# A change to a kernel

A Trainium2 kernel in raw Bass. Each change is traced through the code before it is run; then its result is given, and at the end why.

## The inputs

The reference program's inputs, by name, type and shape:

~~~text
x: float32 [8, 256, 512]
pos_BxS: int32 [8, 256]
cond_2048: float32 [8, 512]
mask_1x1xSxS_ff0: float32 [1, 1, 256, 256]
L0_cond_ln1_w: float32 [512]
L0_cond_ln1_tw: float32 [512, 512]
L0_cond_ln2_w: float32 [512]
L0_cond_ln2_tw: float32 [512, 512]
L0_cond_Wq: float32 [512, 512]
L0_cond_Wk: float32 [64, 512]
L0_cond_Wv: float32 [64, 512]
L0_cond_Wo: float32 [512, 512]
L0_cond_Wg: float32 [2048, 512]
L0_cond_Wu: float32 [2048, 512]
L0_cond_Wd: float32 [512, 2048]
L1_cond_Wqkv: float32 [1536, 512]
L1_cond_q_bias: float32 [512]
L1_cond_v_bias: float32 [512]
L1_cond_scale_mul_log: float32 [1, 16, 1, 1]
L1_cond_Wproj: float32 [512, 512]
L1_cond_bproj: float32 [512]
L1_cond_Wada: float32 [3072, 512]
L1_cond_bada: float32 [3072]
L1_cond_Wfc1: float32 [2048, 512]
L1_cond_bfc1: float32 [2048]
L1_cond_Wfc2: float32 [512, 2048]
L1_cond_bfc2: float32 [512]
L2_cond_W_ada: float32 [1024, 512]
L2_cond_b_ada: float32 [1024]
L2_cond_Wq: float32 [512, 512]
L2_cond_Wkd: float32 [128, 512]
L2_cond_Wku: float32 [128, 128]
L2_cond_Wvu: float32 [128, 128]
L2_cond_Wo: float32 [512, 512]
L3_cond_W1: float32 [8, 64, 256]
L3_cond_b1: float32 [8, 256]
L3_cond_W2: float32 [8, 256, 64]
L3_cond_b2: float32 [8, 64]
L3_cond_emb_W: float32 [512, 1024]
L3_cond_emb_b: float32 [1024]
L3_cond_ln_g: float32 [512]
L3_cond_ln_b: float32 [512]
L3_cond_out_W: float32 [512, 512]
L3_cond_out_b: float32 [512]
~~~

## The kernel

This version passes the check below. Parts that the changes do not touch are left out, as marked.

~~~python
import math
from contextlib import ExitStack
import concourse.bass as bass
import numpy as np
from concourse import mybir
F32 = mybir.dt.float32
F32R = mybir.dt.float32r
I32 = mybir.dt.int32
ACT = mybir.ActivationFunctionType
ALU = mybir.AluOpType
AX = mybir.AxisListType.X
TOK = 2048
NB = 4
ADA_TILES = 48
COLS = {}
def _cols():
    at = 0
    for name, n in (("ln1_w", 4), ("ln2_w", 4), ("bada1", 24), ("bproj", 4), ("q_bias", 4), ("bfc1", 16),
                    ("bfc2", 4), ("bada2", 8), ("emb_b", 8), ("ln_g", 4), ("ln_b", 4), ("out_b", 4),
                    ("b1", 16), ("b2", 4), ("sml", 4), ("invf", 1), ("head", 4)):
        COLS[name] = at
        at += n
    return at
NCOL = _cols()
UNIT = 2048
class Queue:
    def __init__(self, sem):
        self.sem, self.n, self.items, self.seen = sem, 0, [], {}
    def wait(self, *tokens):
        for t in tokens:
            if t is None:
                continue
            if isinstance(t, list):
                self.wait(*t)
                continue
            sem, value = t
            if self.seen.get(id(sem), 0) < value:
                self.seen[id(sem)] = value
                self.items.append((None, sem, value))
    def __call__(self, fn, *tokens):
        self.wait(*tokens)
        self.n += 1
        self.items.append((fn, self.sem, 1))
        return (self.sem, self.n)
    def quiet(self, fn, *tokens):
        self.wait(*tokens)
        self.items.append((fn, None, 0))
    def dma(self, fn, sem, count, *tokens):
        self.wait(*tokens)
        self.items.append((fn, sem, 16))
        return (sem, 16 * count)
    def run(self, eng):
        for fn, sem, value in self.items:
            if fn is None:
                eng.wait_ge(sem, value)
            else:
                ins = fn(eng)
                if sem is not None:
                    ins.then_inc(sem, value)
class Ring:
    def __init__(self, bufs):
        self.bufs, self.free, self.at = bufs, [[] for _ in bufs], 0
    def take(self):
        n = len(self.bufs)
        idle = [i for i in range(n) if self.free[(self.at + i) % n] is not None]
        assert idle, "all in use"
        k = (self.at + idle[0]) % n
        self.at = (k + 1) % n
        free, self.free[k] = self.free[k], None
        return k, self.bufs[k], free
def halves(ap):
    return ap.rearrange("p (b s) -> p b s", b=2)
def program(nc, xT, pos, condT, biasd, cols, vbrow, consts, tab2, wpack, adaw, out):
    ctx = ExitStack()
    with ctx:
        def sb(name, shape, dt=F32, st=ctx):
            return st.enter_context(nc.sbuf_tensor(name, shape, dt))
        def sem(name):
            return ctx.enter_context(nc.semaphore(name))
        P, A, D, G, S = (Queue(sem(n)) for n in ("s_pe", "s_act", "s_dve", "s_pool", "s_sp"))
        X = sb("X", [128, 4, TOK])
        W = sb("W", [128, 4, 2, UNIT], F32R)
        ST = sb("ST", [128, 2, 512])
        T = sb("T", [128, 2, 512])
        MEAN = sb("MEAN", [128, 512])
        RSTD = sb("RSTD", [128, 512])
        FB = sb("FB", [128, 3, 512])
        ident = sb("ident", [128, 128])
        ones = sb("ones", [128, 128])
        CV = sb("CV", [128, NCOL])
        ADA = sb("ADA", [128, ADA_TILES, 8])
        CT = sb("CT", [128, 2, 4, 8])
        SM = sb("SM", [128, 4])
        NM = sb("NM", [128, 4, 12])
# ... lines 95 to 97 left out
        banks = [ctx.enter_context(nc.psum_tensor(f"B{i}", [128, 512], F32)) for i in range(8)]
        SP = Ring(banks[0:4])
        TP = DP = Ring(banks[4:8])
        F = Ring([FB[:, i, :] for i in range(3)])
        NMR = Ring([NM[:, i, :] for i in range(4)])
        def col(name, i=0):
            return CV[:, COLS[name] + i:COLS[name] + i + 1]
        s_c, s_x, s_o = sem("s_c"), sem("s_x"), sem("s_o")
        nconst = [0]
        def const(dst, src):
            nconst[0] += 1
            return S.dma(lambda e: e.dma_start(dst, src), s_c, nconst[0])
        const(ident[:, :], consts[0])
        const(CV[:, :], cols)
        T_CONST = const(CT[:, 0, :, :], condT)
# ... lines 113 to 118 left out
        T_ONES = G(lambda e: e.memset(ones[:, :], 1.0))
        T_SILU = A(lambda e: e.activation(CT[:, 1, :, :], CT[:, 0, :, :], ACT.Silu), T_CONST)
# ... lines 121 to 126 left out
        def stage_load(src):
            k, buf, free = stage.take()
            st_n[k] += 1
            return k, buf, S.dma(lambda e: e.dma_start(buf, src), s_st[k], st_n[k], *free)
        def load(u, pieces=4):
            s = u % 4
            for p in range(pieces):
                k, buf, t = stage_load(wpack[:, u * UNIT + 512 * p:u * UNIT + 512 * p + 512])
                hi, lo = (W[:, s, i, 512 * p:512 * p + 512] for i in (0, 1))
                th = G(lambda e, hi=hi, buf=buf: e.tensor_scalar(hi, buf, 1.0, 0.0, ALU.mult, ALU.add), t, wfree[s])
                tl = G(lambda e, hi=hi, lo=lo, buf=buf: e.tensor_tensor(lo, buf, hi.bitcast(F32), ALU.subtract), th)
                stage.free[k] = [tl]
            wready[u] = tl
        def wv(u, off, k, n, c0, c1):
            a = off + k * n
            return tuple(W[:, u % 4, i, a + c0:a + c1] for i in (0, 1))
        ada_tok = {}
        def ada(j):
# ... lines 145 to 165 left out
        def product(bank, parts, x_w_ready, n=512, closes=True):
            P.wait(*x_w_ready)
            last = len(parts) - 1
            for i, (w, x) in enumerate(parts):
                P.quiet(lambda e, w=w, x=x, i=i: e.matmul(bank, w[0], x[0], start=(i == 0), stop=False))
                P.quiet(lambda e, w=w, x=x: e.matmul(bank, w[0], x[1], start=False, stop=False))
                fn = lambda e, w=w, x=x, i=i: e.matmul(bank, w[1], x[0], start=False, stop=(i == last))
                if i < last:
                    P.quiet(fn)
            return P(fn)
        def split(hi, lo, src, ready, ehi=None, elo=None):
            if ehi is A:
                th = A(lambda e: e.activation(hi, src, ACT.Copy), *ready)
            else:
                th = D(lambda e: e.tensor_copy(hi, src), *ready)
            q = elo or D
            tl = q(lambda e: e.tensor_tensor(lo, src, hi.bitcast(F32), ALU.subtract), th, *ready)
            return [th, tl]
        norm_free = {"T0": [], "T1": [], "MEAN": [], "RSTD": [], "R4": []}
        def total(ready):
            k, bank, free = DP.take()
            tp = P(lambda e: e.matmul(bank[:, :], ones[:, :], T[:, 0, :], start=True, stop=True), *ready, *free)
            return k, bank, tp
        def norm_stats(src, ready, centred, eps):
            nf = norm_free
# ... lines 191 to 239 left out
        def norm_final(src, hdst, n, scale_j, shift_j, free, toks, act=None):
            tr, tm = norm_free["stats"]
            for c in range(4):
# ... lines 243 to 269 left out
                yield
        def run(steps):
            for _ in steps:
                pass
        def xs(n):
            return lambda c: X[:, c, 512 * n:512 * n + 512]
        xready = [[xload[n]] for n in range(NB)]
        def attention(L, u0, hfree0, prefetch, hook):
# ... lines 278 to 280 left out
            with st:
                H = sb(f"H_{L}", [128, 2, 4, 512], F32R, st)
                Q = sb(f"Q_{L}", [128, 2, 2, 512], F32R, st)
                KB = sb(f"KB_{L}", [128, 2, 2, nh, 256], F32R, st)
                CX = sb(f"CX_{L}", [128, 2, 4, 512], F32R, st)
                KH = sb(f"KH_{L}", [128, 2, 512], F32R, st)
                V = sb(f"V_{L}", [128, 2, 4, 128], F32, st)
                SS = sb(f"SS_{L}", [128, 3, nh, 256], F32, st)
                PT = sb(f"PT_{L}", [128, 2, 2, nh, 128], F32, st)
                TB = sb(f"TB_{L}", [128, 2, 512], F32, st)
                rotm = sb(f"rotm_{L}", [128, 128], F32, st) if L != 1 else None
                F4 = sb(f"F4_{L}", [128, 512], F32, st) if L == 1 else None
            CK = W[:, (u0 + 1) % 4, :, 1024:1536]
# ... lines 294 to 297 left out
            def nstats(n):
                return norm_stats(xs(n), xready[n], L > 0, eps)
            def nfinal(n):
                for c in range(4):
                    for q in (A, D):
                        q.wait(ada_tok[scale_j + c], ada_tok[shift_j + c] if shift_j is not None else None)
                hready[n] = []
                yield from norm_final(xs(n), lambda c: (H[:, 0, c, :], H[:, 1, c, :]), n, scale_j, shift_j,
                                      list(hfree), hready[n])
            run(nstats(0))
            run(nfinal(0))
            yield
            barrier = [(q.sem, q.n) for q in (P, A, D, G)]
# ... lines 311 to 330 left out
            def trig(n):
                kf, f, ff = F.take()
                npos[0] += 1
                t = S.dma(lambda e: e.dma_start(f.bitcast(I32),
                                                pos[0:1, 512 * n:512 * n + 512].broadcast_to([128, 512])),
                          s_tb, npos[0], *ff)
                kg, g, gf = F.take()
                t = D(lambda e: e.tensor_copy(g, f.bitcast(I32)), t, *gf)
                t = D(lambda e: e.tensor_scalar(g, g, col("invf"), None, ALU.mult), t)
                big = 12582912.0
                t = D(lambda e: e.tensor_scalar(f, g, 1.0 / (2 * math.pi), big, ALU.mult, ALU.add), t)
                t = D(lambda e: e.tensor_scalar(f, f, big, None, ALU.subtract), t)
                for c in TWO_PI:
                    t = D(lambda e, c=c: e.scalar_tensor_tensor(g, f, -c, g, ALU.mult, ALU.add), t)
                t1 = D(lambda e: e.tensor_scalar(f, g, PI, -PI, ALU.min, ALU.max), t)
                ts = A(lambda e: e.activation(TB[:, 1, :], f, ACT.Sin), t1, *tab["free"])
                t = D(lambda e: e.tensor_scalar(g, g, math.pi / 2, None, ALU.add), t)
                t = D(lambda e: e.tensor_scalar(f, g, PI, -2 * math.pi, ALU.is_gt, ALU.mult), t, ts)
                t = D(lambda e: e.tensor_tensor(g, g, f, ALU.add), t)
                t = D(lambda e: e.tensor_scalar(g, g, PI, -PI, ALU.min, ALU.max), t)
                tc = A(lambda e: e.activation(TB[:, 0, :], g, ACT.Sin), t)
                F.free[kf], F.free[kg] = [t, ts], [tc]
                tab["ready"] = [ts, tc]
            qslot = Ring([Q[:, i, :, :] for i in range(2)])
            vslot = Ring([V[:, i, :, :] for i in range(2)])
            kbfree = [[tz], [tz]]
            qr, vr, kr = {}, {}, [None, None]
            khfree, khr = [], [None]
            r16free = [[], []]
            hp = [(H[:, 0, c, :], H[:, 1, c, :]) for c in range(4)]
            def rope(bank, tp, kb):
                kf, f, ff = F.take()
                tf = A(lambda e: e.activation(f, bank[:, :], ACT.Copy), tp, *ff)
                DP.free[kb] = [tf]
                yield
                k2, b2, fr2 = DP.take()
                t2 = P(lambda e: e.matmul(b2[:, :], rotm[:, :], f, start=True, stop=True), tf, *fr2)
                kg, g, gf = F.take()
                if L == 0:
                    cos, sin = halves(TB[:, 0, :]), halves(TB[:, 1, :])
                else:
                    cos, sin = (TB[:, 0, 256 * x:256 * x + 256].unsqueeze(1).broadcast_to([128, 2, 256]) for x in (0, 1))
                td = D(lambda e: e.tensor_tensor(halves(g), halves(b2[:, :]), sin, ALU.mult), t2, *tab["ready"], *gf)
                DP.free[k2] = [td]
                tc = G(lambda e: e.tensor_tensor(halves(f), halves(f), cos, ALU.mult), t2, *tab["ready"])
                t = D(lambda e: e.tensor_tensor(f, f, g, ALU.add), td, tc)
                F.free[kg] = [t]
                tab["free"] = [td, tc]
                yield kf, f, t
            def unit_norm(bank, tp, kb, bias, smc, x):
                kf, f, ff = F.take()
                kg, g, gf = F.take()
                if bias is None:
                    tf = A(lambda e: e.activation(f, bank[:, :], ACT.Copy), tp, *ff)
                    tg = A(lambda e: e.activation(g, bank[:, :], ACT.Square), *gf)
                else:
                    tf = A(lambda e: e.activation(f, bank[:, :], ACT.Identity, bias=bias), tp, *ff)
                    tg = A(lambda e: e.activation(g, bank[:, :], ACT.Square, bias=bias), *gf)
                DP.free[kb] = [tf, tg]
                yield
                k2, b2, fr2 = DP.take()
                P.wait(tg, *fr2)
                for m in range(4):
                    t2 = P(lambda e, m=m: e.matmul(b2[:, 4 * m:4 * m + 4], g[:, 128 * m:128 * m + 128],
                                                   CV[:, COLS["head"]:COLS["head"] + 4], start=True, stop=True))
                r0, r1 = R16[:, x, 0, :], R16[:, x, 1, :]
                td = D(lambda e: e.tensor_scalar(r0, b2[:, 0:16], 1e-24, None, ALU.max), t2, *r16free[x])
                DP.free[k2] = [td]
                tg = G(lambda e: e.tensor_tensor(r1, r0, mhalf[:, :], ALU.pow), td, *r16free[x])
                r16free[x] = [A(lambda e: e.activation(g.rearrange("p (a d) -> p a d", d=32),
                                                       r1.unsqueeze(2).broadcast_to([128, 16, 32]), ACT.Copy), tg, t2)]
                yield
                k3, b3, fr3 = DP.take()
                P.wait(*r16free[x], *fr3)
                for m in range(4):
                    t3 = P(lambda e, m=m: e.matmul(b3[:, 128 * m:128 * m + 128],
                                                   g[:, 128 * m:128 * m + 128], ident[:, :], start=True, stop=True))
                F.free[kg] = [t3]
                t = D(lambda e: e.scalar_tensor_tensor(f, f, smc, b3[:, :], ALU.mult, ALU.mult), t3, tf, T_SM)
                DP.free[k3] = [t]
                yield kf, f, t
            def dense(n, unit, off, ncols, c0, c1):
                kb, bank, free = DP.take()
                tp = product(bank[:, :], [(wv(unit, off, c, ncols, c0, c1), hp[c]) for c in range(4)],
                             [wready[unit], *hready[n], *free])
                return kb, bank, tp
            s_kb = [sem(f"s_kb{L}{i}") for i in range(2)]
            nkb = [0, 0]
            def fill(b):
                for x in range(nh):
                    p = slice(hd * x, hd * x + hd)
                    nkb[b] += 1
                    t = S.dma(lambda e, p=p, x=x: e.dma_start(
                    KB[p, b, :, x, :].bitcast(F32), KH[p, :, 256 * b:256 * b + 256].bitcast(F32)),
                              s_kb[b], nkb[b], *kbfree[b], *khr[0])
                kr[b] = [t]
                khfree.append(t)
            def piece_q(n, t):
                kb, bank, tp = dense(n, u0, 0, 512, 128 * t, 128 * t + 128)
                if L == 1:
                    un = unit_norm(bank, tp, kb, col("q_bias", t), SM[:, t:t + 1], 0)
                    next(un)
                    yield
                    next(un)
                    yield
                    kf, f, tq = next(un)
                else:
                    ro = rope(bank, tp, kb)
                    next(ro)
                    yield
                    kf, f, tq = next(ro)
                ks, q, qf = qslot.take()
                tk = split(q[:, 0, :], q[:, 1, :], f, [tq, *qf], None, G)
                F.free[kf] = tk
                qr[n, t] = (ks, q, tk)
            def piece_k(n, t):
                if L == 1:
                    kb, bank, tp = dense(n, u0 + 1, 0, 512, 128 * t, 128 * t + 128)
                    un = unit_norm(bank, tp, kb, None, 1.0, 1)
                    next(un)
                    yield
                    next(un)
                    yield
                    kf, f, tq = next(un)
                elif L == 0:
                    kb, bank, tp = dense(n, u0 + 1, 0, 128, 0, 128)
                    ro = rope(bank, tp, kb)
                    next(ro)
                    yield
                    kf, f, tq = next(ro)
                else:
                    kb, bank, tp = dense(n, u0 + 1, 0, 128, 0, 128)
                    tk = split(CK[:, 0, :], CK[:, 1, :], bank[:, :], [tp, *ckfree], A)
                    DP.free[kb] = tk
                    ckr[0] = tk
                    yield
                    kb, bank, free = DP.take()
                    tp = product(bank[:, :], [(wv(u0 + 1, 512, 0, 128, 0, 128), (CK[:, 0, :], CK[:, 1, :]))],
                                 [*tk, *free])
                    ro = rope(bank, tp, kb)
                    next(ro)
                    yield
                    kf, f, tq = next(ro)
                khr[0] = split(KH[:, 0, :], KH[:, 1, :], f, [tq, *khfree], None, G)
                khfree.clear()
                F.free[kf] = khr[0]
            def piece_v(n, t):
                kb, bank, free = DP.take()
                vc = 64 if L == 0 else 128
                for m in range(4):
                    dst = bank[:, m * vc:m * vc + vc]
                    tk = slice(128 * m, 128 * m + 128)
                    if L == 2:
                        parts = [((CK[:, 0, tk], CK[:, 1, tk]), wv(u0 + 1, 640, 0, 128, 0, 128))]
                        tp = product(dst, parts, [*ckr[0], *free])
                        ckfree[:] = [tp]
                    else:
                        w = [wv(u0 + 1, 512, c, 64, 0, 64) if L == 0 else
                             wv(u0 + 2, 0, c, 512, 128 * t, 128 * t + 128) for c in range(4)]
                        parts = [((H[:, 0, c, tk], H[:, 1, c, tk]), w[c]) for c in range(4)]
                        tp = product(dst, parts, [wready[u0 + 1 if L == 0 else u0 + 2], *hready[n], *free])
                ks, v, vf = vslot.take()
                vs = bank[:, 0:4 * vc].rearrange("p (m d) -> p m d", m=4)
                if L == 1:
                    vb = TB[:, 1, 128 * t:128 * t + 128].unsqueeze(1).broadcast_to([128, 4, 128])
                    tv = D(lambda e: e.tensor_tensor(v, vs, vb, ALU.add), tp, ttb, *vf)
                else:
                    tv = A(lambda e: e.activation(v[:, :, 0:vc], vs, ACT.Copy), tp, *vf)
                DP.free[kb] = [tv]
                vr[n, t] = (ks, v, tv)
            ckfree, ckr = [], [None]
            sslot = Ring([SS[:, i, :, :] for i in range(3)])
            sr = {}
            sc = {0: 0.125, 1: 1.0, 2: 1.0 / math.sqrt(32.0)}[L]
            def unit(i):
                return i // 8, (i // 2) % 4, i % 2
            def keys(qt):
                return 128 if L == 2 and qt == 0 else 256
            def scores(i, qt):
                n, t, b = unit(i)
                ks, q, tq = qr[n, t]
                w = keys(qt)
                per = 512 // w
                qs = slice(256 * b + 128 * qt, 256 * b + 128 * qt + 128)
                srcs, tps, bks = [], [], []
                for j in range(nh // per):
                    kb, bank, free = SP.take()
                    bks.append(kb)
                    kk = [KB[:, b, x, per * j:per * j + per, 0:w] for x in (0, 1)]
                    tps.append(product(bank[:, :].rearrange("p (h k) -> p h k", h=per),
                                       [((q[:, 0, qs], q[:, 1, qs]), kk)], [*kr[b], *tq, *free]))
                    srcs += [bank[:, w * x:w * x + w] for x in range(per)]
                if qt == 1:
                    kbfree[b] = [tps[-1]]
                    if b == 1:
                        qslot.free[ks] = [tps[-1]]
                k3, s, sf = sslot.take()
                kn, nm, nf = NMR.take()
                if L == 0:
                    tm = D(lambda e: e.reduce_max(nm[:, 0:2], bank[:, :].rearrange("p (h k) -> p h k", h=2), AX),
                           tps[-1], *nf)
                else:
                    bias = TB[:, 0, 256 * qt:256 * qt + w] if L == 1 else TB[:, 1, 256 * qt:256 * qt + w]
                    for h in range(nh):
                        tm = D(lambda e, h=h: e.tensor_tensor_reduce(
                            out=s[:, h, 0:w], in0=srcs[h], in1=bias, scale=1.0, scalar=-3.0e38, op0=ALU.add,
                            op1=ALU.max, accum_out=nm[:, h:h + 1]), tps[h // per], ttb, *sf, *nf)
                    for kb in bks:
                        SP.free[kb] = [tm]
                tn = D(lambda e: e.tensor_scalar(nm[:, 4:4 + nh], nm[:, 0:nh], -sc, None, ALU.mult), tm)
                for h in range(nh):
                    src = srcs[h] if L == 0 else s[:, h, 0:w]
                    te = A(lambda e, h=h, src=src: e.activation(s[:, h, 0:w], src, ACT.Exp, bias=nm[:, 4 + h:5 + h],
                                                               scale=sc, accum_out=nm[:, 8 + h:9 + h]), tn, *sf)
                if L == 0:
                    for kb in bks:
                        SP.free[kb] = [te]
                return k3, s, kn, nm, te
            def normalise(i, qt, state):
                k3, s, kn, nm, te = state
                w = keys(qt)
                tr = D(lambda e: e.reciprocal(nm[:, 0:nh], nm[:, 8:8 + nh]), te)
                for h in range(nh):
                    tg = G(lambda e, h=h: e.tensor_scalar(s[:, h, 0:w], s[:, h, 0:w], nm[:, h:h + 1], 1.0,
                                                          ALU.mult, ALU.mult), tr)
                NMR.free[kn] = [tg]
                sr[i, qt] = (k3, s, tg)
            pslot = Ring([PT[:, i, :, :, :] for i in range(2)])
            pr = {}
            def turn(i, qt):
                k3, s, ts = sr[i, qt]
                kts = keys(qt) // 128
                kp, p, pf = pslot.take()
                toks = []
                per = 4 // nh
                P.wait(ts)
                for k0 in range(0, kts, per):
                    kb, bank, free = TP.take()
                    P.wait(*free)
                    for x in range(per):
                        for h in range(nh):
                            tp = P(lambda e, h=h, x=x, k0=k0, bank=bank: e.transpose(
                                bank[:, 128 * (nh * x + h):128 * (nh * x + h) + 128],
                                s[:, h, 128 * (k0 + x):128 * (k0 + x) + 128], ident[:, :]))
                    dst = p[:, k0:k0 + per, :, :].rearrange("p a h q -> p (a h q)")
                    if (k0 + (qt if nh == 2 else 0)) % 2 == 0:
                        toks.append(A(lambda e, dst=dst, bank=bank: e.activation(dst, bank[:, :], ACT.Copy), tp, *pf))
                    else:
                        toks.append(D(lambda e, dst=dst, bank=bank: e.tensor_copy(dst, bank[:, :]), tp, *pf))
                    TP.free[kb] = [toks[-1]]
                sslot.free[k3] = [tp]
                pr[i, qt] = (kp, p, toks)
            cxfree = []
            cxr = {}
            def values(i, qt):
                n, t, b = unit(i)
                kv, v, tv = vr[n, t if L == 1 else 0]
                kb, bank, free = DP.take()
                kp, p, toks = pr[i, qt]
                kts = keys(qt) // 128
                P.wait(tv, *free, *toks)
                for kt in range(kts):
                    for h in range(nh):
                        vcol = slice(0, 64) if L == 0 else slice(32 * h, 32 * h + 32)
                        tp = P(lambda e, h=h, vcol=vcol, kt=kt: e.matmul(
                            bank[hd * h:hd * h + hd, 0:128], v[:, 2 * b + kt, vcol], p[:, kt, h, :],
                            start=(kt == 0), stop=(kt == kts - 1)))
                pslot.free[kp] = [tp]
                if b == 1 and qt == 1 and (L == 1 or t == 3):
                    vslot.free[kv] = [tp]
                o = slice(256 * b + 128 * qt, 256 * b + 128 * qt + 128)
                tk = split(CX[:, 0, t, o], CX[:, 1, t, o], bank[:, 0:128], [tp, *cxfree], A)
                DP.free[kb] = tk
                cxr.setdefault(n, []).extend(tk)
            uo = u0 + (3 if L == 1 else 2)
            def outp(n, m):
                kb, bank, free = DP.take()
                tp = product(bank[:, :], [(wv(uo, 0, c, 512, 128 * m, 128 * m + 128), (CX[:, 0, c, :], CX[:, 1, c, :]))
                                          for c in range(4)], [wready[uo], *cxr[n], *free])
                xb = X[:, m, 512 * n:512 * n + 512]
                if L == 1:
                    kf, f, ff = F.take()
                    for b in range(2):
                        h = slice(256 * b, 256 * b + 256)
                        g = ADA[:, 8 + m, 2 * n + b:2 * n + b + 1]
                        t = D(lambda e, h=h, g=g: e.tensor_scalar(
                            f[:, h], bank[:, h], col("bproj", m), g, ALU.add, ALU.mult), tp, ada_tok[8 + m], *ff)
                    DP.free[kb] = [t]
                    t = G(lambda e: e.tensor_tensor(xb, xb, f, ALU.add), t)
                    F.free[kf] = [t]
                else:
                    t = D(lambda e: e.tensor_tensor(xb, xb, bank[:, :], ALU.add), tp)
                    DP.free[kb] = [t]
                xready[n] = xready[n] + [t]
                cxfree[:] = [tp]
            todo = {}
            def at(h, fn):
                todo.setdefault(h, []).append(fn)
            def steps(gen, hs):
                for h in hs[:-1]:
                    at(h, lambda: next(gen, None))
                at(hs[-1], lambda: run(gen))
            for n in range(NB):
                for t in range(4):
                    s4 = 4 * (4 * n + t) - 6
                    if s4 < -2:
                        continue
                    if L == 1:
                        steps(piece_q(n, t), [s4 - 0.5, s4, s4 + 1])
                        steps(piece_k(n, t), [s4 + 0.5, s4 + 1, s4 + 2])
                        at(s4 + 2, lambda n=n, t=t: piece_v(n, t))
                    elif L == 0:
                        steps(piece_q(n, t), [s4 - 0.5, s4])
                        if t == 0:
                            steps(piece_k(n, t), [s4 + 0.5, s4 + 1])
                            at(s4 + 2, lambda n=n, t=t: piece_v(n, t))
                    else:
                        steps(piece_q(n, t), [s4 + 0.5, s4 + 1])
                        if t == 0:
                            steps(piece_k(n, t), [s4 - 0.5, s4, s4 + 1])
                            at(s4 + 2, lambda n=n, t=t: piece_v(n, t))
                    if L == 1 or t == 0:
                        at(s4 + (2 if L == 1 else 1), lambda: fill(0))
                        at(s4 + 3, lambda: fill(1))
                if n + 1 < NB:
                    steps(nstats(n + 1), [16 * n + x for x in (1, 3, 4, 5, 6)])
                    last = 16 * n + {0: 6, 1: 8, 2: 7}[L]
                    at(last, lambda: hfree.__setitem__(slice(None), [(P.sem, P.n)]))
                    steps(nfinal(n + 1), [last, last, last + 1, last + 1])
                    if L == 0:
                        at(last + 1, lambda n=n: trig(n + 1))
                    for m in range(4):
                        at(16 * n + 16 + (m // 2) / 2, lambda n=n, m=m: outp(n, m))
            for h, units in prefetch.items():
                for u in units:
                    def pre(u=u):
                        wfree[u % 4] = (P.sem, P.n)
                        load(u)
                    at(h, pre)
            at(58, lambda: hook([(P.sem, P.n)]) if hook else None)
            if L == 0:
                trig(0)
            run(piece_q(0, 0))
            run(piece_k(0, 0))
            piece_v(0, 0)
            fill(0)
            fill(1)
            for h in range(-2, 64):
                for fn in todo.get(h - 0.5, []):
                    fn()
                if h + 2 < 64:
                    ij = divmod(h + 2, 2)
                    state = scores(*ij)
                if h >= 1:
                    values(*divmod(h - 1, 2))
                if h >= 0:
                    turn(*divmod(h, 2))
                for fn in todo.get(h, []):
                    fn()
                if h + 2 < 64:
                    normalise(*ij, state)
            values(31, 1)
            for m in range(4):
                outp(3, m)
            wfree[uo % 4] = (P.sem, P.n)
            if L == 1:
                F.bufs.pop()
                assert F.free.pop() is not None
                F.at %= 3
            yield
        def mlp(L, u0, hfree0, hook):
            st = ExitStack()
            with st:
                H = sb(f"HM_{L}", [128, NB, 2, 4, 512], F32R, st)
                GG = sb(f"GG_{L}", [128, 2, 2, 2, 512], F32R, st)
                GB = sb(f"GB_{L}", [128, 4, 8], F32, st)
            scale_j = {0: 4, 1: 20}[L]
            shift_j = {0: None, 1: 28}[L]
            hready = {}
            def norm(n):
                yield from norm_stats(xs(n), xready[n], L > 0, 1e-6)
                for c in range(4):
                    for q in (A, D):
                        q.wait(ada_tok[scale_j + c], ada_tok[shift_j + c] if shift_j is not None else None)
                hready[n] = []
                yield from norm_final(xs(n), lambda c: (H[:, n, 0, c, :], H[:, n, 1, c, :]), n,
                                      scale_j, shift_j, hfree0 if n == 0 else [], hready[n])
            run(norm(0))
            yield -1
            barrier = [(q.sem, q.n) for q in (P, A, D, G)]
            for q in (P, A, D, G, S):
                q.wait(*barrier)
            gslot = Ring([GG[:, i, :, :, :] for i in range(2)])
            gr = {}
            def units(c):
                if L == 0:
                    g = u0 + (c // 2) * 3 + (0 if c % 2 == 0 else 2)
                    return (g, 0), (u0 + (c // 2) * 3 + 1, 1024 * (c % 2))
                return (u0 + c, 0), (u0 + c, 1024)
            def done(k):
                seen = set()
                for c, n in order[k + 1:]:
                    seen |= {units(c)[0][0], units(c)[1][0]}
                c, n = order[k]
                return sorted({units(c)[0][0], units(c)[1][0]} - seen)
            def up(k):
                c, n = order[k]
                (u, _), _ = units(c)
                kg, g, gf = gslot.take()
                toks = []
                for j in range(2):
                    bks, tps = [], []
                    for x in range(2 if L == 0 else 1):
                        kb, bank, free = SP.take()
                        bks.append((kb, bank))
                        tps.append(product(bank[:, :], [
                            (wv(u, 1024 * x, kc, 256, 128 * j, 128 * j + 128), (H[:, n, 0, kc, :], H[:, n, 1, kc, :]))
                            for kc in range(4)], [wready[u], *hready[n], *free]))
                    kf, f, ff = F.take()
                    b0 = bks[0][1]
                    if L == 0:
                        b1 = bks[1][1]
                        t = A(lambda e, f=f, b0=b0: e.activation(f, b0[:, :], ACT.Silu), tps[0], *ff)
                        SP.free[bks[0][0]] = [t]
                        t = D(lambda e, f=f, b1=b1: e.tensor_tensor(f, f, b1[:, :], ALU.mult), t, tps[1])
                        SP.free[bks[1][0]] = [t]
                    else:
                        bias = col("bfc1", 2 * c + j)
                        t = A(lambda e, f=f, b0=b0, bias=bias: e.activation(f, b0[:, :], ACT.Gelu_apprx_tanh, bias=bias),
                              tps[0], *ff)
                        SP.free[bks[0][0]] = [t]
                    sp = split(g[:, 0, j, :], g[:, 1, j, :], f, [t, *gf], A)
                    F.free[kf] = sp
                    toks += sp
                gr[k] = (kg, g, toks)
            def down(k):
                c, n = order[k]
                _, (u, off) = units(c)
                kg, g, toks = gr[k]
                for m in range(4):
                    ring = (TP, DP)[m % 2]
                    kb, bank, free = ring.take()
                    tp = product(bank[:, :], [(wv(u, off, kc, 512, 128 * m, 128 * m + 128), (g[:, 0, kc, :], g[:, 1, kc, :]))
                                              for kc in range(2)], [wready[u], *toks, *free])
                    xb = X[:, m, 512 * n:512 * n + 512]
                    if L == 0:
                        t = D(lambda e, xb=xb, bank=bank: e.tensor_tensor(xb, xb, bank[:, :], ALU.add), tp,
                              *xready[n])
                    else:
                        t0 = []
                        for b in range(2):
                            h = slice(256 * b, 256 * b + 256)
                            gm = ADA[:, 12 + m, 2 * n + b:2 * n + b + 1]
                            if c == 0:
                                gb = GB[:, m, 2 * n + b:2 * n + b + 1]
                                t0 = [D(lambda e, xb=xb, h=h, gb=gb: e.tensor_scalar(
                                    xb[:, h], xb[:, h], gb, None, ALU.add), T_GB, *hready[n], *xready[n])]
                            t = D(lambda e, xb=xb, h=h, gm=gm, bank=bank: e.scalar_tensor_tensor(
                                xb[:, h], bank[:, h], gm, xb[:, h], ALU.mult, ALU.add), tp, *t0, *xready[n])
                    ring.free[kb] = [t]
                gslot.free[kg] = [tp]
                xready[n] = [t]
            if L == 1:
                for m in range(4):
                    T_GB = D(lambda e, m=m: e.tensor_scalar(GB[:, m, :], ADA[:, 12 + m, :], col("bfc2", m), None, ALU.mult),
                             ada_tok[12 + m])
            up(0)
            for k in range(32):
                if k + 1 < 32:
                    up(k + 1)
                if k < NB - 1:
                    run(norm(k + 1))
                down(k)
                for u in done(k):
                    wfree[u % 4] = (P.sem, P.n)
                if k == 29:
                    hook([(P.sem, P.n)])
                yield k
        order = [(0, 0), (1, 0), (0, 1), (1, 1), (0, 2), (0, 3), (1, 2), (1, 3)]
        order += [(c, n) for c in range(2, 8) for n in range(NB)]
        def tail(u0, hfree0):
            st = ExitStack()
            with st:
                XH = sb("XH", [128, 2, 4, 512], F32R, st)
                HH = sb("HH", [128, 2, 2, 4, 512], F32R, st)
                Z = sb("Z", [128, 2, 4, 512], F32R, st)
                Y = sb("Y", [128, 4, 512], F32, st)
            tg = []
            for c in range(4):
                s, h = ADA[:, 40 + c, :], ADA[:, 44 + c, :]
                t = D(lambda e, s=s, h=h, c=c: e.scalar_tensor_tensor(h, s, col("ln_b", c), h, ALU.mult, ALU.add),
                      ada_tok[40 + c], ada_tok[44 + c])
                tg.append(D(lambda e, s=s, c=c: e.tensor_scalar(s, s, col("ln_g", c), None, ALU.mult), t))
            xhr, xhfree, yr, yfree, zfree, zr = {}, list(hfree0), {}, [], [], {}
            hslot = Ring([HH[:, i, :, :, :] for i in range(2)])
            def xsplit(n):
                toks = []
                for c in range(4):
                    toks.append(split(XH[:, 0, c, :], XH[:, 1, c, :], xs(n)(c), [*xready[n], *xhfree], A, G))
                xhr[n] = toks
            def groups(n):
                toks = []
                hs = {}
                def first(t):
                    kh, h, hf = hslot.take()
                    ht = []
                    for m in range(4):
                        kb, bank, free = SP.take()
                        tp = product(bank[:, :], [(wv(u0, 512 * t, 0, 512, 128 * m, 128 * m + 128),
                                                   (XH[:, 0, t, :], XH[:, 1, t, :]))], [wready[u0], *xhr[n][t], *free])
                        kf, f, ff = F.take()
                        b = col("b1", 4 * t + m)
                        ta = A(lambda e, f=f, bank=bank, b=b: e.activation(f, bank[:, :], ACT.Gelu, bias=b), tp, *ff)
                        SP.free[kb] = [ta]
                        sp = split(h[:, 0, m, :], h[:, 1, m, :], f, [ta, *hf])
                        F.free[kf] = sp
                        ht += sp
                    hs[t] = (kh, h, ht)
                    if t == 3:
                        xhfree[:] = [(P.sem, P.n)]
                def second(t):
                    kh, h, ht = hs[t]
                    kb, bank, free = DP.take()
                    tp = product(bank[:, :], [(wv(u0 + 1, 512 * t, m, 128, 0, 128), (h[:, 0, m, :], h[:, 1, m, :]))
                                              for m in range(4)], [wready[u0 + 1], *ht, *free])
                    hslot.free[kh] = [tp]
                    ty = A(lambda e: e.activation(Y[:, t, :], bank[:, :], ACT.Identity, bias=col("b2", t)), tp, *yfree)
                    DP.free[kb] = [ty]
                    toks.append(ty)
                first(0)
                for t in range(4):
                    if t < 3:
                        first(t + 1)
                    second(t)
                yr[n] = toks
            def znorm(n):
                yield from norm_stats(lambda c: Y[:, c, :], yr[n], True, 1e-5)
                A.wait(*tg)
                zr[n] = []
                yield from norm_final(lambda c: Y[:, c, :], lambda c: (Z[:, 0, c, :], Z[:, 1, c, :]), n, 40, 44,
                                      list(zfree), zr[n], ACT.Silu)
                yfree[:] = zr[n]
            def last(n):
                for m in range(4):
                    kb, bank, free = TP.take()
                    tp = product(bank[:, :], [(wv(u0 + 2, 0, c, 512, 128 * m, 128 * m + 128), (Z[:, 0, c, :], Z[:, 1, c, :]))
                                              for c in range(4)], [wready[u0 + 2], *zr[n], *free])
                    xb = X[:, m, 512 * n:512 * n + 512]
                    t = D(lambda e, xb=xb, bank=bank, m=m: e.scalar_tensor_tensor(
                        xb, bank[:, :], col("out_b", m), xb, ALU.add, ALU.add), tp, *xready[n])
                    TP.free[kb] = [t]
                    nout[0] += 1
                    S.dma(lambda e, xb=xb, m=m: e.dma_start(out[:, m, 512 * n:512 * n + 512], xb), s_o, nout[0], t)
                zfree[:] = [tp]
# ... lines 885 to 891 left out
            for n in range(NB):
# ... lines 893 to 895 left out
                if n + 1 < NB:
                    groups(n + 1)
                last(n)
            S.wait((s_o, 16 * nout[0]))
            yield
        T_SM0 = D(lambda e: e.tensor_scalar(SM[:, :], CV[:, COLS["sml"]:COLS["sml"] + 4], math.log(100.0), None, ALU.min))
        T_SM = A(lambda e: e.activation(SM[:, :], SM[:, :], ACT.Exp), T_SM0)
# ... lines 903 to 911 left out
        def early(name, make):
            def hook(free):
                phases[name] = make(free)
                next(phases[name])
            return hook
        first = attention(0, 0, [], {54: [4], 56: [5]}, early("mlp0", lambda free: mlp(0, 3, free, hook_a1)))
        hook_a1 = early("att1", lambda free: attention(1, 15, free, {54: [19], 55: [20], 56: [21]}, hook_m1))
# ... lines 919 to 947 left out
        def _(eng):
            S.run(eng)
        @block.gpsimd
        def _(eng):
            G.run(eng)
        @block.scalar
        def _(eng):
            A.run(eng)
        @block.vector
        def _(eng):
            D.run(eng)
        @block.tensor
        def _(eng):
            P.run(eng)
def _last_use(L, u, k):
    if L == 0:
        g, w = divmod(u - 3, 3)
        c = 2 * g + (0 if w == 0 else 1)
    else:
        c = u - 19
    return k >= {0: 5, 1: 7}.get(c, 4 * c + 3)
PI = 3.1415925
_c1 = 6.28125
_c2 = float(np.float32(np.round((2 * math.pi - _c1) * 2 ** 19) / 2 ** 19))
_c3 = float(np.float32(2 * math.pi - _c1 - _c2))
TWO_PI = (_c1, _c2, _c3)
def _rows(w):
    k = w.shape[0] // 128
    return np.ascontiguousarray(w.reshape(k, 128, w.shape[1]).transpose(1, 0, 2).reshape(128, -1))
def _vec(v):
    return np.ascontiguousarray(v.reshape(-1, 128).T)
def kernel(**inputs):
    import concourse.bacc as bacc
# ... lines 981 to 984 left out
    def unit(*parts):
        u = np.concatenate(parts, axis=1)
        if u.shape[1] < UNIT:
            u = np.concatenate([u, np.zeros((128, UNIT - u.shape[1]), f)], axis=1)
        units.append(u)
# ... lines 990 to 1016 left out
    for e in range(8):
        t, r = divmod(e, 2)
        gw1[t, 64 * r:64 * r + 64, 256 * r:256 * r + 256] = g["L3_cond_W1"][e]
        for m in range(2):
# ... lines 1021 to 1030 left out
    cols = np.concatenate([
# ... lines 1032 to 1035 left out
        np.tile(inv, 4)[:, None], np.repeat(np.eye(4, dtype=f), 32, axis=0)], axis=1)
# ... lines 1037 to 1048 left out
    ang = np.tile(fr.astype(f), 8)[:, None].astype(f) * np.arange(256, dtype=f)[None]
# ... lines 1050 to 1062 left out
    aps = [nc.dram_tensor(f"in_{k}", a.shape, mybir.dt.from_np(a.dtype), kind="ExternalInput").ap()
           for k, a in arrays.items()]
    o = nc.dram_tensor("out_xT", (128, 4, TOK), F32, kind="ExternalOutput").ap()
    program(nc, *aps, o)
    r = run_bass_kernel_spmd(nc, [{f"in_{k}": a for k, a in arrays.items()}], core_ids=[0])
    y = r.results[0]["out_xT"]
    return np.ascontiguousarray(y.transpose(2, 1, 0)).reshape(8, 256, 512)
~~~

## The check

Each version is built for the chip and then run in the instruction-level simulator with its race detector on. The run must end, and the outputs must be finite and agree with the reference within bounds. A version can fail by a data race, a semaphore race, a deadlock, NaN or inf, wrong values, a read of memory that it has not written, or a refusal by the build. The simulator fills memory that was never written with NaN and refuses most reads of bytes that still belong to an earlier tile.

## Change 1, to the kernel above

~~~diff
--- before.py
+++ after.py
@@ -524,6 +524,11 @@
                     kbfree[b] = [tps[-1]]
                     if b == 1:
                         qslot.free[ks] = [tps[-1]]
+                return srcs, tps, bks, bank
+            def softmax(i, qt, state):
+                srcs, tps, bks, bank = state
+                w = keys(qt)
+                per = 512 // w
                 k3, s, sf = sslot.take()
                 kn, nm, nf = NMR.take()
                 if L == 0:
@@ -638,7 +643,7 @@
                     if L == 1:
                         steps(piece_q(n, t), [s4 - 0.5, s4, s4 + 1])
                         steps(piece_k(n, t), [s4 + 0.5, s4 + 1, s4 + 2])
-                        at(s4 + 2, lambda n=n, t=t: piece_v(n, t))
+                        at(s4 + 1.5, lambda n=n, t=t: piece_v(n, t))
                     elif L == 0:
                         steps(piece_q(n, t), [s4 - 0.5, s4])
                         if t == 0:
@@ -655,8 +660,10 @@
                 if n + 1 < NB:
                     steps(nstats(n + 1), [16 * n + x for x in (1, 3, 4, 5, 6)])
                     last = 16 * n + {0: 6, 1: 8, 2: 7}[L]
+                    if L == 1:
+                        last -= 0.5
                     at(last, lambda: hfree.__setitem__(slice(None), [(P.sem, P.n)]))
-                    steps(nfinal(n + 1), [last, last, last + 1, last + 1])
+                    steps(nfinal(n + 1), [last, last + 0.5, last + 0.5, last + 1])
                     if L == 0:
                         at(last + 1, lambda n=n: trig(n + 1))
                     for m in range(4):
@@ -676,15 +683,17 @@
             fill(0)
             fill(1)
             for h in range(-2, 64):
+                if h >= 1:
+                    values(*divmod(h - 1, 2))
                 for fn in todo.get(h - 0.5, []):
                     fn()
                 if h + 2 < 64:
                     ij = divmod(h + 2, 2)
                     state = scores(*ij)
-                if h >= 1:
-                    values(*divmod(h - 1, 2))
                 if h >= 0:
                     turn(*divmod(h, 2))
+                if h + 2 < 64:
+                    state = softmax(*ij, state)
                 for fn in todo.get(h, []):
                     fn()
                 if h + 2 < 64:
~~~

### Trace

1. The diff, hunk by hunk.
 - `scores` now ends after the P products (SP banks, `kbfree`, `qslot.free`). A new `softmax` takes `sslot` and `NMR` slots and emits the D and A work.
 - `piece_v` for L == 1 moves from s4+2 to s4+1.5 (V slots, DP banks, H).
 - `last` drops by 0.5 for L == 1. `nfinal` steps become last, last+0.5, last+0.5, last+1 (H, `hfree`).
 - In the loop, `values(h-1)` moves ahead of the h-0.5 work (CX, PT, V, DP banks). `softmax` follows `turn`.

2. Does `softmax` see every name it needs? It unpacks `srcs, tps, bks, bank`, recomputes `w` and `per`, and takes `s`, `nm` itself. `L`, `nh`, `sc`, `ttb` come from the enclosing function. Its five-element return is what `normalise` unpacks. For L == 0 there is one bank per call (nh = 2, w = 256, per = 2), so `bank` is the whole score tile. Closed.

3. Can the SP ring run dry while a tile waits for `softmax`? With nh = 4 and w = 256, two of four banks are None between `scores` and `softmax`. Only `turn` runs between, and it takes TP banks 4 to 7. The frees `SP.free[kb] = [tm]` or `[te]` land in the same iteration. Closed.

4. SS slots: `turn(h)` now sets `sslot.free[k3] = [tp]` before `softmax(h+2)` takes one. Only tile h+1 is still held. NMR is released by `normalise` each iteration. PT has 2 slots: `values(h-1)` releases one before `turn(h)` takes. Closed.

5. V slots for L == 1. `piece_v(n, t)` runs in iteration h = 16n+4t-4, in the half list. The slot of t-2 is released by the values call of index 16n+4(t-2)+3, which runs at h = 16n+4t-4. For t = 2, n = 0, both are at h = 4. Is the slot None when taken? `values` is now the first call of the iteration, so `vslot.free[kv] = [tp]` precedes the take. For t = 1, h = 0, slot 1 is idle from the start. Closed.

6. H reuse for L == 1. The last readers of H for n are q at 16n+5.5, k at 16n+6.5 and `piece_v(n, 3)` at 16n+7.5. `last` is now 16n+7.5, and `piece_v` was appended to that list earlier, so `hfree` = (P.sem, P.n) covers it. `nfinal` runs at 7.5, 8, 8, 8.5, before q(n+1, 0) at 16n+9.5. For L == 0 the steps are 6, 6.5, 6.5, 7 and for L == 2 they are 7, 7.5, 7.5, 8, also before 9.5. The body of `norm_final` is partly left out, so its F slot use at 7.5 stays unjudged.

7. Deadlock: each wait names a token already emitted when the wait is recorded, and each engine replays its list in that order. Program order in Python is therefore a valid order for all engines. The reordering adds no cycle.

8. CX: who reads it, and when? `outp(n, m)` reads `CX[:, 0, c, :]` and `CX[:, 1, c, :]` for all four c, all 512 columns. Its schedule is `at(16 * n + 16 + (m // 2) / 2, ...)`: m = 0, 1 at 16n+16 and m = 2, 3 at 16n+16.5. The key 16n+16.5 is fetched by `todo.get(h - 0.5, [])` at h = 16n+17.

9. Who writes CX around then? `values` of index 16n+16 (batch n+1, t = 0, b = 0, qt = 0) runs at h = 16n+17. It executes `split(CX[:, 0, t, o], CX[:, 1, t, o], bank[:, 0:128], [tp, *cxfree], A)` with o = 0:128. Before the change the half list came first, so outp(n, 2) and outp(n, 3) were emitted and had set `cxfree[:] = [tp]` before this write. After the change `values` is first.
 With n = 0, L = 0:
 - h = 16: values(7,1) finishes batch 0; later outp(0,0), outp(0,1) set `cxfree` to the token of outp(0,1).
 - h = 17: values(8,0) writes CX[:, :, 0, 0:128] for batch 1, waiting only for its own tp and outp(0,1).
 - h = 17, half list: outp(0,2), outp(0,3) read CX[:, :, 0, 0:128], expecting batch 0.

10. Does any wait order that write against those reads? outp(0,2) waits on `wready[uo], *cxr[n], *free`. `cxr[0]` holds only batch 0 tokens, because the new split went to `cxr[1]`. For `free`, the DP takes at h = 16 are values, turn (one bank for L = 0), outp0, outp1; at h = 17 values takes the first of these banks again and outp(0,2) takes turn's bank. That bank's token is the copy from turn at h = 16, emitted before the new split. outp(0,3) takes outp0's bank, whose token is the D add of outp0, also older. So P goes from the matmuls of values(8,0) straight to reading CX, while A, released by those same matmuls, writes CX hi and D then writes CX lo. The Trainium skill's overview states that the engines run in parallel and synchronise only through semaphores; no semaphore stands between this pair.

11. Could the write always land first or last in a harmless way? If A wins, outp(0,2) and outp(0,3) use batch 1 context for 128 columns, which is wrong; if P wins, the result is right by luck. Either way the pair is unordered.

12. Do later trips repeat it? n = 1 and n = 2 have it at h = 33 and h = 49, in all three layers. Batch 3 is safe: `outp(3, m)` runs after `values(31, 1)` with no later values call.

13. Other effects of the move: `values` reads PT from `turn(h-1)` with `*toks`, and V with `tv`. Both are emitted in earlier iterations. `kbfree`, `kr` and `fill` keep their order against `scores`, which still sits between the half and whole lists.

14. Weighing: no build refusal or deadlock appears in the printed lines. The certain fault is CX: the write by A and D at h = 17 of the first attention layer against P's reads in outp(0,2) and outp(0,3). Wrong values are the possible numerical consequence, but they are judged only after the run, while the unordered pair is met during it. The forecast is a data race on CX.

Verdict before the run: it fails with a data race (chance of passing: 3 in 100).

### Result

The version failed with a data race.

~~~text
RaceCondition: Single-core race (core 0)
WRITE(CX_0) without proper synchronization with prior op READ(CX_0) which is PE instruction #480, but this WRITE is only synchronized with PE instructions through #465.
Prior Instruction I-12423 :  PE Matmult out=[dt.float32@B7_set:[[512, 128], [1, 512]]] in=[dt.float32r@CX_0_set:[[4096, 128], [1, 512]], dt.float32r@W_set+10624:[[16384, 128], [1, 128]]] start_tensor_calc=False stop_tensor_calc=False tile_size=(128, 128) tile_position=(0, 0) 
Current Instruction I-3059 : ACT Activation wait:S[s_pe]>=205 out=[dt.float32r@CX_0_set:[[4096, 128], [1, 128]]] in=[dt.float32@B5_set:[[512, 128], [1, 128]], 0, 1, 0] func=ActivationFunctionType.Copy  update:S[s_act]++1
~~~

## Trying a fix

Steps 9 and 10 found this fault. The ACT write from B5 into CX_0 waits for s_pe>=205, reaching PE #465. PE #480 reads column block c = 0; W offset 10624 = 8192 + 2048 + 384 makes it outp(0,3). All four outp calls must precede values(8,0).

~~~diff
--- before.py
+++ after.py
@@ -668,5 +668,5 @@
                         at(last + 1, lambda n=n: trig(n + 1))
                     for m in range(4):
-                        at(16 * n + 16 + (m // 2) / 2, lambda n=n, m=m: outp(n, m))
+                        at(16 * n + 15.5 + (m // 2) / 2, lambda n=n, m=m: outp(n, m))
             for h, units in prefetch.items():
                 for u in units:
~~~

All four calls now run at h = 16n+16, after values(16n+15), which completes CX, and before values(16n+16), whose split then waits for outp(n,3). For L == 1 the first pair runs while piece_k holds two of four F slots, so one is idle. DP banks are not held across steps. The other moves keep their tokens. A fault hidden behind the first race, perhaps in a left-out normalisation line, is the remaining risk. Chance of passing: 90 in 100.

The patched version passed the check.

The run confirms that queuing every `outp` before the next batch's `values` clears the race; the patched version was not run on a chip. This cures the fault and keeps both pairs and the change. It gives up the later slot: the first pair now precedes `scores` and `turn`. Putting `values` back after the half list would undo that move. "so one is idle" undercounts: two of four F slots are idle. That DP banks are never held across steps rests partly on left-out `norm_stats` lines.

## Why change 1 failed

The rule is that a buffer shared by two engines may be rewritten by one of them only by a write that is ordered after every read of its old contents by the other, directly or through a chain of waits. It comes from the message and from the Trainium skill's overview, which calls unsynchronised access by parallel engines a real hazard. Before the change the half list ran ahead of `values`, so `cxfree` named the last `outp` of the batch. A chip could mix batch 1 context into batch 0's projection (not run).

The trace in hindsight. The forecast was right, and steps 8 to 10 decided it. The result confirms step 10 for the A write; the D write of the low half was not named. The repeats at h = 33 and 49 and in later layers (step 12) were not reached in the failing run, and the call for L = 2 is not printed. Step 6 leaned on the partly omitted `norm_final` and said so; the patched version keeps that schedule and passed.

To carry over. When a writer's work moves past other work in a hand-built schedule, list each reader of its buffer that it passes, and check that every free token, here `cxfree`, still covers the last reader when the next writer takes it.
